# A change to a kernel

A Trainium2 kernel in raw Bass. Each change is traced through the code before it is run; then its result is given, and at the end why.

## The inputs

From the reference program:

~~~python
kernel_name = 'mk_gps_d2_gnn_r8_ede1a0'
~~~

The reference program's inputs, by name, type and shape:

~~~text
x: float32 [384, 1024]
src: int32 [12288]
dst: int32 [12288]
edge_type_5: int32 [12288]
L0_gnn_edge_type_weights: float32 [4]
L0_gnn_wq: float32 [1024, 1024]
L0_gnn_bq: float32 [1024]
L0_gnn_wk: float32 [1024, 1024]
L0_gnn_bk: float32 [1024]
L0_gnn_wv: float32 [1024, 1024]
L0_gnn_bv: float32 [1024]
L0_gnn_wiq: float32 [1024, 1024]
L0_gnn_biq: float32 [1024]
L0_gnn_wik: float32 [1024, 1024]
L0_gnn_bik: float32 [1024]
L0_gnn_wiv: float32 [1024, 1024]
L0_gnn_biv: float32 [1024]
L0_gnn_wo: float32 [1024, 1024]
L0_gnn_bo: float32 [1024]
L0_mix_beta: float32 [16]
L0_mix_Wq: float32 [1024, 1024]
L0_mix_bq: float32 [1024]
L0_mix_Wk: float32 [1024, 1024]
L0_mix_bk: float32 [1024]
L0_mix_Wv: float32 [1024, 1024]
L0_mix_bv: float32 [1024]
L0_mix_Wo: float32 [1024, 1024]
L0_mix_bo: float32 [1024]
L0_ffn_wqkv: float32 [24, 1024]
L0_ffn_w1: float32 [8, 704, 1024]
L0_ffn_w2: float32 [8, 1024, 352]
L1_gnn_W: float32 [1024, 1024]
L1_gnn_a: float32 [1, 2048]
L1_mix_W_Q: float32 [1024, 1024]
L1_mix_W_K: float32 [1024, 1024]
L1_mix_W_V: float32 [1024, 1024]
L1_mix_W_fc: float32 [1024, 1024]
L1_mix_gamma: float32 [1024]
L1_mix_beta: float32 [1024]
L1_ffn_centroids: float32 [8, 1024]
L1_ffn_w1: float32 [8, 1024, 512]
L1_ffn_b1: float32 [8, 512]
L1_ffn_w2: float32 [8, 512, 1024]
L1_ffn_b2: float32 [8, 1024]
L1_ffn_gamma: float32 [8, 1024]
L1_ffn_beta: float32 [8, 1024]
~~~

## The kernel

This version passes the check below. Parts that the changes do not touch are left out, as marked.

~~~python
from contextlib import ExitStack
import numpy as np
import concourse.bass as bass
from concourse import mybir
F32 = mybir.dt.float32
F16 = mybir.dt.float16
BF16 = mybir.dt.bfloat16
I32 = mybir.dt.int32
U32 = mybir.dt.uint32
ALU = mybir.AluOpType
ACT = mybir.ActivationFunctionType
AX = mybir.AxisListType
P = 128
N = 384
NB = N // P
D = 1024
KB = D // P
# ... lines 18 to 21 left out
GT_ = 8
# ... lines 23 to 26 left out
NE = 8
F1 = 512
FB1 = F1 // P
SLOTS = 8
EPS = 1e-5
# ... lines 32 to 34 left out
CH_O = CH_B + 24
CH_L1 = CH_O + 16
CH_F1 = CH_L1 + 40
CHUNKS = CH_F1 + 64
UPW = 2 * 2 * F0
CAP = 128
LAST = F0 - 2 * P
ROUNDS = NB - 1
HC = CAP // 2
# ... lines 44 to 51 left out
C_GAM = 112
C_BET = 176
C_EW = 240
NCOLS = 244
TP0 = 2 * NB
T_A = TP0
T_B = T_A + 48
T_O = T_B + 16
T_LN2 = T_O
# ... lines 61 to 66 stand in the diff
PR_NUM = PR_KV + 8
EW, GL, G2, ZE, EL, AF = range(1, 7)
MIXED, ALBC, AFF = range(1, 4)
DIAG, CETS = range(1, 3)
class RouteSems:
    def __init__(self, sem, tag):
        self.assigned = sem(tag + "assigned")
        self.ranked = sem(tag + "ranked")
        self.flagged = sem(tag + "flagged")
        self.slots = sem(tag + "slots")
        self.listed = sem(tag + "listed")
        self.rows_known = sem(tag + "rows_known")
# ... lines 79 to 82 left out
class PassSems:
    def __init__(self, sem, tag, kind, over):
        self.gathered = sem(tag + "gathered")
        self.weights = over and sem(tag + "weights")
        self.xt_ready = sem(tag + "xt_ready")
        self.xt_done = sem(tag + "xt_done")
# ... lines 89 to 100 left out
        self.eng, self.sem, self.n, self.off = eng, sem, 0, 0
# ... lines 102 to 110 left out
def program(nc, x, stream, c32, c16, cols_d, edges_d, erows_d, up0_d, dn0_d, wqkv_d, cent_d,
            bo_g, bo_m, a_lr, gam_d, bet_d, b2_d,
            xs, ys, yo, keys_d, w_lo, w_hi, n_lo, n_hi, out):
    with ExitStack() as ctx:
        def sb(name, shape, dt=F32):
            return ctx.enter_context(nc.sbuf_tensor(name, shape, dt))
        def sem(name):
            return ctx.enter_context(nc.semaphore(name))
        ring = sb("ring", [P, SLOTS, 1024])
        xr = sb("xr", [P, NB, D])
        xn = sb("xn", [P, NB, D])
        xnT = sb("xnT", [P, KB, N])
        Y = sb("Y", [P, 6, KB * N])
        G = sb("G", [P, 9216])
        mask = sb("mask", [P, NB, N])
        CT = sb("CT", [P, NB, N])
        rows = sb("rows", [P, 2, D])
        k32 = sb("k32", [P, c32.shape[1]])
        k16 = sb("k16", [P, c16.shape[1]], F16)
        cols = sb("cols", [P, NCOLS])
        scale = sb("scale", [P, 64])
# ... lines 132 to 148 left out
        cent = sb("cent", [P, KB, NE])
# ... lines 150 to 152 left out
        mv = sb("mv", [P, NB, 2])
        ve = sb("ve", [P, NB])
# ... lines 155 to 157 left out
        rstd = sb("rstd", [P, NB])
# ... lines 159 to 165 left out
        bank = [ctx.enter_context(nc.psum_tensor(f"bank{i}", [P, 512], F32)) for i in range(8)]
        ident = k32[:, 0:128]
        bdx = k32[:, 128:258]
        bd = k32[:, 128:256]
        later = k32[:, 258:386]
        ones = k32[:, 386:514]
        iota8 = k32[:, 514:538].rearrange("p (b e) -> p b e", b=NB)
        ebase = k32[:, 538:562]
        beyond = k32[:, 562:563]
        same = k32[:, 563:691]
        hbase = k32[:, 691:715]
        iota = k16[:, 0:384]
# ... lines 178 to 183 stand in the diff
            return Y[:, s, :].rearrange("p (k n) -> p k n", k=KB)
        def YN(s):
            return Y[:, s, :].rearrange("p (b d) -> p b d", b=NB)
        landed = [sem(f"landed{r}") for r in range(SLOTS)]
        chunk_used = sem("chunk_used")
# ... lines 189 to 193 left out
        dn_in = sem("dn_in")
        dn_last = sem("dn_last")
        xs_stored = sem("xs_stored")
        back_in = [sem(f"back_in{b}") for b in range(NB)]
        R0, R1 = RouteSems(sem, "r0_"), RouteSems(sem, "r1_")
        M0, M1s = PassSems(sem, "m0_", 0, False), PassSems(sem, "m1_", 1, False)
        O0, O1 = PassSems(sem, "o0_", 0, True), PassSems(sem, "o1_", 1, True)
        l1_rows_in = sem("l1_rows_in")
        b2_in = sem("b2_in")
        ostep = [sem("o0_step"), sem("o1_step")]
        dstep = sem("dstep")
        astep = sem("astep")
        gstep = sem("gstep")
        var_ready = sem("var_ready")
# ... lines 208 to 210 left out
        pe_output = sem("pe_output")
        pe_input = sem("pe_input")
        xn_ready = sem("xn_ready")
# ... lines 214 to 244 left out
        block_done = sem("block_done")
# ... lines 246 to 249 left out
        product_taken = sem("product_taken")
        zf_done = sem("zf_done")
        xh_ready = sem("xh_ready")
# ... lines 253 to 263 left out
        S = G[:, 0:4 * NB * N].rearrange("p (u b n) -> p u b n", u=4, b=NB)
        PT = G[:, 4608:4608 + 4 * NB * N].rearrange("p (u b n) -> p u b n", u=4, b=NB)
        XgT = [Y[:, a, o:o + 1024].rearrange("p (k n) -> p k n", k=KB) for a, o in ((0, 0), (2, 1024))]
        Xg = Y[:, 0, 1024:2048]
# ... lines 268 to 270 left out
        hT = Y[:, 1, 1920:2432].rearrange("p (f n) -> p f n", f=4)
        ringf = ring[:].rearrange("p r n -> p (r n)")
        dnb = Y[0:LAST, 2, 0:1024]
        dnb_over = G[0:LAST, 8192:9216]
        slot = Y[:, 5, 0:1536].bitcast(F16).rearrange("p (b e n) -> p b e n", b=NB, e=NE)
# ... lines 276 to 281 stand in the diff
        CET = G[:, 1040:1040 + NB * N].rearrange("p (b n) -> p b n", b=NB)
        eT = G[:, 2304:2304 + NB * N].rearrange("p (b n) -> p b n", b=NB)
        dg = G[:, 3456:3456 + NB * P].rearrange("p (b n) -> p b n", b=NB)
        rden = Y[:, 3, 0:2 * N].rearrange("p (q n) -> p q n", q=2)
        rsm = G[:, 3860:3860 + NB]
        rsi = G[:, 3864:3864 + NB]
        a_l = Y[:, 5, 0:1024]
        a_r = Y[:, 5, 1024:2048]
        prod = Y[:, 5, 2048:3072]
        b2row = Y[:, 5, 2048:3072]
# ... lines 292 to 301 stand in the diff
        def _(sp):
            for b in range(NB):
                sp.dma_start(xr[:, b, :], x[b * P:(b + 1) * P, :]).then_inc(x_in[b], 16)
            def load(r, c):
                sp.dma_start(ring[:, r, :], stream[c]).then_inc(landed[r], 16)
# ... lines 307 to 314 left out
            def load_keys(layer):
                for q in range(2):
                    sp.dma_start(rows[:, q, :].rearrange("p (t n) -> p t n", t=GT_),
                                 keys_d[bass.ds((layer + HG * q) * GT_, GT_), :].unsqueeze(0)
                                 .to_broadcast([P, GT_, P])).then_inc(key_rows_in, 16)
            def next_chunk(g, r):
                sp.wait_ge(chunk_used, 8 * g - 7 + r)
                load(r, 8 * g + r)
# ... lines 323 to 337 left out
            def load_dn(e):
                sp.dma_start(ringf[:, 6144:8192].rearrange("p (k n) -> p k n", k=2),
                             dn0_d[e, 0:2 * P, :].rearrange("(k p) n -> p k n", p=P)).then_inc(dn_in, 16)
                sp.dma_start(dnb, dn0_d[e, 2 * P:F0, :]).then_inc(dn_in, 16)
            for j in range(4):
                sp.wait_ge(chunk_used, CH_L1 - 8 + ((j + 1) * UPW - 1) // 1024 + 1)
                load_up(0, j)
            sp.wait_ge(chunk_used, CH_L1)
# ... lines 346 to 350 left out
            def next_up(e):
                for j in range(4):
                    sp.wait_ge(M0.up_used, 4 * e - 3 + j)
                    load_up(e, j)
            next_up(1)
            with sp.Fori(2, NE) as e:
                next_up(e)
                sp.wait_ge(M0.dn_used, e - 1)
                load_dn(e - 1)
            sp.wait_ge(M0.up_used, 4 * NE)
            for b in range(NB):
                sp.wait_ge(back_in[b], 32)
            for r in range(6):
                load(r, CH_L1 + r)
# ... lines 365 to 377 stand in the diff
                    sp.wait_ge(quarter_in[r], 16 * NE + 32 * i)
                sp.dma_start(w2_of[i][r], stream[CH_F1 + 16 * i + 8 + r]).then_inc(quarter_in[r % 4], 16)
            def load_b2(i):
# ... lines 381 to 400 stand in the diff
                    sp.wait_ge(M1s.up_used, 4 * i - 7 + j)
                    for r in (j, 4 + j):
                        load_w1(i, r)
            for i in range(1, PAIRS):
                if i < PAIRS - 1:
                    for j in range(4):
                        sp.wait_ge(M1s.dn_used, 4 * i - 3 + j)
# ... lines 408 to 411 left out
                sp.wait_ge(M1s.y_done, i)
# ... lines 413 to 418 left out
        def _(pool):
# ... lines 420 to 463 left out
            pool.wait_ge(xn_ready, NB)
            for b in range(NB):
                pool.tensor_tensor(xr[:, b, :], xr[:, b, :], rows[:, 0, :], ALU.add).then_inc(bias_added, 1)
            pool.wait_ge(bias_added, NB)
            pool.dma_start(rows[:, 0, :], gam_d.to_broadcast([P, D])).then_inc(l1_rows_in, 16)
            pool.dma_start(rows[:, 1, :], bet_d.to_broadcast([P, D])).then_inc(l1_rows_in, 16)
            def gather(dst, src, col, done):
# ... lines 471 to 483 stand in the diff
                for b in range(NB):
                    for c in range(choices):
                        gather(back[:, c * NB + b, :], ys, 8 + c * NB + b, back_in[b])
            def overflow(R, S, kind, choices, rounds, last):
                for v in range(rounds * NE):
# ... lines 489 to 491 left out
                    if kind == 0:
                        for j in range(4):
                            pool.dma_start(G[:, j * UPW:(j + 1) * UPW], up0_d[e, j]).then_inc(S.weights, 16)
# ... lines 495 to 498 left out
                    else:
                        for r in range(SLOTS):
                            c = CH_F1 + 16 * (e // 2) + 8 * (r // 4) + 4 * (e % 2) + r % 4
                            pool.dma_start(G[:, r * 1024:(r + 1) * 1024], stream[c]).then_inc(S.weights, 16)
                        pool.dma_start(b2row, b2_d[e].to_broadcast([P, D])).then_inc(S.weights, 16)
# ... lines 504 to 527 left out
        def _(act):
# ... lines 529 to 534 left out
            def store_block(src, b):
                act.dma_start(xs[b * P:(b + 1) * P, :], src[:, b, :]).then_inc(xs_stored, 16)
            def seed(n, b=0, z=NB):
                act.wait_ge(var_ready, n + 1)
                act.activation(lnv[:, b:z], ve[:, b:z], ACT.Sqrt).then_inc(rstd_seed, 1)
# ... lines 540 to 560 left out
            def evict_T(layer, m):
                if isinstance(layer, int):
                    dst = Y[:, layer, m * N:(m + 1) * N]
                    sc = scale[:, layer * 8 + m:layer * 8 + m + 1]
                    bi = sbias[:, layer * 8 + m:layer * 8 + m + 1]
                else:
                    dst = Y[:, bass.ds(layer, 1), m * N:(m + 1) * N].rearrange("p a n -> p (a n)")
# ... lines 568 to 592 left out
            with act.Fori(0, 2) as j:
                for m in range(KB):
                    act.wait_ge(chunk_used, CH_B + 8 * j + m + 1)
                    act.activation(Y[:, bass.ds(j, 1), m * N:(m + 1) * N].rearrange("p a n -> p (a n)"),
                                   bank[m % 2][:, 0:N], ACT.Identity,
                                   bias=sbias[:, bass.ds(j * 8 + 48 + m, 1)],
                                   scale=scale[:, bass.ds(j * 8 + 48 + m, 1)]).then_inc(t_evicted, 1)
# ... lines 600 to 643 left out
            def rows_T(S, v, kind, e, buf=0):
                for i in range(2):
# ... lines 646 to 649 left out
                    else:
                        for k in range(4):
                            g = 8 * e + 4 * i + k
                            last = act.activation(XgT[buf][:, 4 * i + k, :], bank[i][:, k * P:(k + 1) * P], ACT.Identity,
                                                  scale=cols[:, bass.ds(g + C_GAM, 1)],
                                                  bias=cols[:, bass.ds(g + C_BET, 1)])
                    last.then_inc(S.xt_done, 1)
            def act_hidden(S, v, kind, e):
# ... lines 658 to 660 left out
                else:
                    act.wait_ge(S.ht_ready, v + 1)
                    for f in range(FB1):
                        last = act.activation(hT[:, f, :], bank[4][:, f * P:(f + 1) * P], ACT.Relu,
                                              bias=cols[:, bass.ds(4 * e + C_B1 + f, 1)])
                    last.then_inc(S.ht_done, 1)
            def output(S, v, kind, rows_out, free):
# ... lines 668 to 675 left out
                act.dma_start(rows_out[bass.ds(v * CAP, CAP), :], Yb).then_inc(S.y_stored, 16)
            def act_experts(S):
# ... lines 678 to 688 left out
                with act.Fori(1, NE // 2 - 1) as i:
                    for q in range(2):
                        turn(2 * i + q, q)
                turn(NE - 2, 0)
                turn(NE - 1, 1, last=True)
                output(S, NE - 1, 0, ys, True)
            def pair_rows_T(i):
# ... lines 696 to 707 stand in the diff
                for f in range(FB1):
                    for a in range(2):
                        g = C_B1 + 4 * (2 * i + a) + f
                        last = act.activation(hT[:, f, a * HC:(a + 1) * HC],
                                              bank[4][:, f * P + a * HC:f * P + (a + 1) * HC], ACT.Relu,
                                              bias=cols[:, g:g + 1])
                last.then_inc(M1s.ht_done, 1)
# ... lines 715 to 743 left out
            for half in range(2):
                act.wait_ge(chunk_used, CH_L1 + 16 + 4 * half + 4)
# ... lines 746 to 748 left out
                                   ACT.Copy).then_inc(hkv_done, 1)
            act.wait_ge(act_input, EL)
            act.activation(Y[:, 5, :], Y[:, 5, :], ACT.Exp).then_inc(act_output, 1)
# ... lines 752 to 769 stand in the diff
            act_overflow(R1, O1, 1, 1, ROUNDS1)
        @block.tensor
        def _(pe):
            def turn_block(base, normed_before, b):
                pe.wait_ge(xn_ready, normed_before + b + 1)
                for i in range(2):
                    pe.wait_ge(t_evicted, base + 2 * b + i - 1)
                    for k in range(4):
                        last = pe.transpose(bank[i][:, k * P:(k + 1) * P],
                                            xn[:, b, (4 * i + k) * P:(4 * i + k + 1) * P], ident)
                    last.then_inc(tp_ready, 1)
            def logits(base, W, n, b):
                pe.wait_ge(t_evicted, base + 2 * b + 2)
                for k in range(KB):
                    last = pe.matmul(bank[2][:, b * n:(b + 1) * n], xtok(k, b), W[:, k, :],
# ... lines 785 to 796 stand in the diff
                        last.then_inc(chunk_used, 1)
                if b < NB - 1 and stop:
                    last.then_inc(block_done, 1)
            def chunk_T(r, rhs, free, arrived, to):
                pe.wait_ge(landed[r], arrived)
# ... lines 802 to 805 left out
                last.then_inc(chunk_used, 1)
            def chunk_N(r, lhs, k0, half, arrived, start, stop, before=None):
                pe.wait_ge(landed[r], arrived)
                for k in range(2):
                    for b in range(NB):
                        if before:
                            before(k, b)
                        last = pe.matmul(bank[2 + 3 * half + b][:], lhs(k0 + k, b),
                                         ring[:, r, k * 512:(k + 1) * 512],
                                         start=(start and k == 0), stop=(stop and k == 1), skip_group_check=True)
                last.then_inc(chunk_used, 1)
            def layer_N(g, lhs, arrived, wait_half):
# ... lines 818 to 822 left out
            def tok(area):
                v = YT(area)
                return lambda k, b: v[:, k, b * P:(b + 1) * P]
            def xtok(k, b):
                return xnT[:, k, b * P:(b + 1) * P]
            def first_keys():
                pe.wait_ge(edges_ready, 2)
                for g in range(2):
                    for t in range(GT_):
                        dst = bank[4 + 2 * g + t // 4][:, (t % 4) * P:(t % 4 + 1) * P]
# ... lines 833 to 930 left out
            arrived = 16 * (CH_O // 8 + 2)
            pe.wait_ge(biases_and_gates_in, 64)
            for b in range(NB):
# ... lines 934 to 937 left out
                if b:
                    if b == 1:
                        pe.wait_ge(x1_done, NB)
                    logits(T_LN2, wqkv, 3 * NE, b - 1)
# ... lines 942 to 955 stand in the diff
                    pe.wait_ge(R.slots, e + 1 if turns == NE else min(e, 1) + 1)
                    for b in range(NB):
                        last = pe.matmul(bank[3 if e == 0 else 4][:, e:e + 1], of(b, e), token[:, b:b + 1],
# ... lines 959 to 961 left out
            def turn_rows(S, v, first=False):
                pe.wait_ge(S.gathered, 16 * v + 16)
                if not first:
                    pe.wait_ge(S.xt_done, 2 * v)
                for i in range(2):
# ... lines 967 to 969 left out
                    last.then_inc(S.xt_ready, 1)
            def up(S, v, kind, W, arrived, buf=0):
                pe.wait_ge(S.xt_done, 2 * v + 2)
# ... lines 973 to 1076 left out
            def arr(g):
                return lambda r: 16 * (CH_L1 // 8 + g + 1)
# ... lines 1079 to 1102 left out
            for a in range(8):
                if a == 0:
                    pe.wait_ge(product_taken, 1)
                if a >= 2:
                    pe.wait_ge(product_taken, PR_KV + a - 1)
# ... lines 1108 to 1111 left out
            def attend(a):
                pe.wait_ge(t_evicted, T_Q + a + 1)
                if a < 2:
                    pe.wait_ge(product_taken, PR_KV)
                else:
                    pe.wait_ge(product_taken, PR_NUM + a - 1)
# ... lines 1118 to 1120 left out
            for m in range(KB):
                if m == 0:
                    pe.wait_ge(product_taken, PR_NUM)
                chunk_T(m, lambda k: xnT[:, k, :], T_Q + m - 1, arr(3)(m), m % 2)
# ... lines 1125 to 1153 stand in the diff
                                             XgT[i % 2][:, 2 * j + k, a * HC:(a + 1) * HC], w1_of[i][4 * a + j][:, k * 512:(k + 1) * 512],
                                             start=(j == 0 and k == 0), stop=(j == 3 and k == 1),
                                             skip_group_check=True)
                    last.then_inc(M1s.up_used, 1)
            def down_pair(i):
                pe.wait_ge(M1s.ht_done, i + 1)
                if i:
                    pe.wait_ge(M1s.y_done, i)
                for kk in range(2):
                    for half in range(2):
                        j = 2 * kk + half
                        pe.wait_ge(quarter_in[j], 16 * NE + 32 * i + 32)
                        for k in range(2):
                            for a in range(2):
                                last = pe.matmul(bank[5 + half][a * HC:(a + 1) * HC, :],
                                                 hT[:, 2 * kk + k, a * HC:(a + 1) * HC],
                                                 w2_of[i][4 * a + j][:, k * 512:(k + 1) * 512],
# ... lines 1171 to 1189 stand in the diff
                    down_pair(i - 1)
                if i + 2 < PAIRS:
                    turn_pair_rows(i + 2)
                turn_hidden(M1s, i, 1)
# ... lines 1194 to 1196 left out
        def _(v):
            step = Chain(v, dstep)
            tt, ts, stt = v.tensor_tensor, v.tensor_scalar, v.scalar_tensor_tensor
            def half_stats(src, b, half):
                return v.bn_stats(st[:, b, 6 * half:6 * half + 6], src[:, b, half * 512:(half + 1) * 512])
            def aggregate(b):
# ... lines 1203 to 1208 stand in the diff
                if z == b + 1:
                    step(stt(nwt[:, b:z], rs0[:, b:z], rs0[:, b:z], ve[:, b:z], ALU.mult, ALU.mult))
                else:
                    step(tt(nwt[:, b:z], rs0[:, b:z], rs0[:, b:z], ALU.mult))
                    step(tt(nwt[:, b:z], nwt[:, b:z], ve[:, b:z], ALU.mult))
                step(ts(nwt[:, b:z], nwt[:, b:z], -0.5, 1.5, ALU.mult, ALU.add))
                step(tt(rstd[:, b:z], rs0[:, b:z], nwt[:, b:z], ALU.mult))
            def rstds(n, src, waits=None):
                for b in range(NB):
                    if waits:
                        waits(b)
                    half_stats(src, b, 0)
                    step(half_stats(src, b, 1))
                    aggregate(b)
                rstd_of(n)
# ... lines 1224 to 1226 left out
            def normalise(dst, src, done):
                for b in range(NB):
                    normalise_block(dst, src, b, done)
            rstds(0, xr, lambda b: v.wait_ge(x_in[b], 16))
# ... lines 1231 to 1256 left out
            def dedup(layer, q):
# ... lines 1258 to 1270 left out
                g8 = bass.ds(group * 8, GT_)
# ... lines 1272 to 1325 left out
            def read_scores(g):
# ... lines 1327 to 1329 left out
                for a in range(2):
# ... lines 1331 to 1333 left out
                    v.tensor_tensor_reduce(out=S[:, u, b, :], in0=bank[2 * (g % 2) + a][:, 0:N], in1=mask[:, b, :],
                                           scale=-1.0, scalar=3e38, op0=ALU.add, op1=ALU.min,
# ... lines 1336 to 1380 left out
            def small(a, n):
                return w[:, a:a + n]
# ... lines 1383 to 1393 left out
            m1, m2, i1, dlt = small(3, 3), small(6, 3), small(9, 3), small(0, 3)
            eq = small(96, 24)
            eq3 = eq.rearrange("p (b e) -> p b e", b=NB)
            oh1 = small(120, 24).rearrange("p (b e) -> p b e", b=NB)
            oh2 = small(144, 24).rearrange("p (b e) -> p b e", b=NB)
            def bc(t, n=NE):
                return t.unsqueeze(2).to_broadcast([P, NB, n])
            def first_max(l3, mx, dst, i1=i1):
                step(v.tensor_reduce(mx, l3, AX.X, ALU.max))
# ... lines 1403 to 1410 stand in the diff
            dest, kept, sc, sco = small(768, 6), small(774, 6), small(780, 6), small(786, 6)
            cmax = small(792, 1)
            def b3(t):
# ... lines 1414 to 1431 stand in the diff
                    for e in range(1, NE):
                        one_hot_slots(e, posm).then_inc(R.slots, 1)
                else:
                    half_slots(2, NE).then_inc(R.slots, 1)
                v.wait_ge(R.listed, 2)
                n = NE if R is R0 else PAIRS
                v.tensor_copy(idx[:, 1:n], bank[4][:, 1:n]).then_inc(R.rows_known, 1)
                step(ts(cmax, cmax, float(cap), None, ALU.is_gt))
                layer = 0 if R is R0 else 1
                v.tensor_copy(flag[:, layer:layer + 1], cmax).then_inc(R.flagged, 1)
            def rows_back(oh, rows_, c, score, out_):
                step(tt(b3(ohk), oh, b3(inr), ALU.mult))
                step(tt(t24, ohk, rows_, ALU.mult))
                step(v.tensor_reduce(kept[:, 3 * c:3 * c + 3], b3(ohk), AX.X, ALU.add))
                step(v.tensor_reduce(dest[:, 3 * c:3 * c + 3], b3(t24), AX.X, ALU.add))
# ... lines 1447 to 1453 stand in the diff
                step(ts(inr, rank, float(cap), None, ALU.is_lt))
                for c in range(len(ohs)):
                    rows_back(ohs[c], rowid, c, ss[c], sc)
# ... lines 1457 to 1477 left out
                last.then_inc(S.y_done, 1)
            def v_experts():
                with v.Fori(0, NE) as e:
# ... lines 1481 to 1493 stand in the diff
                chain = Chain(v, ostep[layer])
                ohs, ss = [oh1, oh2][:choices], [m1, m2][:choices]
                with v.If(over > 0):
# ... lines 1497 to 1532 left out
                    for m in range(n):
# ... lines 1534 to 1536 left out
                        stt(xr[:, b, :], Xg, sco[:, m:m + 1], xr[:, b, :], ALU.mult, ALU.add).then_inc(S.turn, 1)
                    v.wait_ge(S.turn, rounds * NE + n + 1)
            v.wait_ge(pe_output, MIXED)
# ... lines 1540 to 1546 left out
            tt(pr3, pr3, m24.unsqueeze(2).to_broadcast([P, 24, NE]), ALU.subtract).then_inc(act_input, 1)
# ... lines 1548 to 1552 left out
            step(v.tensor_reduce(l24, pr3, AX.X, ALU.add))
            step(v.reciprocal(s24, s24))
            step(tt(lg, l24, s24, ALU.mult))
# ... lines 1556 to 1562 stand in the diff
            step(ts(m1, dlt, 1.0, None, ALU.add))
            step(v.reciprocal(m1, m1))
            step(tt(m2, dlt, m1, ALU.mult))
            scores(R0, [oh1, oh2], [m1, m2], CAP, ebase)
# ... lines 1567 to 1608 left out
            for half in range(2):
                for b in range(NB):
                    v.wait_ge(product_ready, 3 * half + b + 1)
                    ts(t_[:, b, half * 512:(half + 1) * 512], bank[2 + 3 * half + b][:], rsi[:, b:b + 1], None,
                       ALU.mult).then_inc(product_taken, 1)
            v.wait_ge(product_taken, PR_KV)
            ts(Y[:, 5, :], Y[:, 4, :], 0.0, None, ALU.min).then_inc(act_input, 1)
            for a in range(8):
                v.wait_ge(product_ready, PR_KV + a + 1)
                tt(kvbd[:, a, :], bank[a % 2][:, 0:P], bd, ALU.mult)
                ts(ksbd[:, a, :], bd, bank[a % 2][:, P:P + 1], None, ALU.mult).then_inc(product_taken, 1)
# ... lines 1620 to 1622 left out
            step(stt(xf, Y[:, 5, :], -1.0, xf, ALU.add, ALU.add))
            for a in range(8):
                v.wait_ge(product_ready, PR_NUM + a + 1)
                r_ = rden[:, a % 2, :]
# ... lines 1627 to 1665 stand in the diff
            step(v.tensor_reduce(m1, gat3, AX.X, ALU.add))
            scores(R1, [oh1], [m1], HC, hbase)
            v_pairs()
            v.wait_ge(feats_added, NB)
            v_overflow(R1, O1, 1, 1, 1, HC, ROUNDS1, 40)
            for b in range(NB):
                v.wait_ge(back_in[b], 48)
                stt(xr[:, b, :], back[:, b, :], sc[:, b:b + 1], xr[:, b, :], ALU.mult, ALU.add).then_inc(y_ready, 1)
# ... lines 1674 to 1682 left out
def weight_stream(I):
# ... lines 1684 to 1694 left out
    stream = np.concatenate(parts)
    assert stream.shape[0] == CHUNKS
    return stream
def constants():
    f = np.float32
    part, col = np.arange(P)[:, None], np.arange(P)[None, :]
    ident = (part == col).astype(f)
    bd = (part // DH == col // DH).astype(f)
    headcol = (part // DH == np.arange(2)[None, :]).astype(f)
    later = (col > part).astype(f)
    iota8 = np.tile(np.arange(NE, dtype=f) + 100, (P, NB))
    beyond = (TABLE + part).astype(f)
    same = later + f(2.0 ** -8)
# ... lines 1708 to 1714 stand in the diff
    from concourse.bass_utils import run_bass_kernel_spmd as run
    I = {k: np.asarray(a) for k, a in inputs.items()}
    c32, c16 = constants()
    def col(a, m=KB):
        return a.reshape(m, P).T
    cols = np.concatenate(
# ... lines 1721 to 1750 left out
~~~

## The check

Each version is built for the chip and then run in the instruction-level simulator with its race detector on. The run must end, and the outputs must be finite and agree with the reference within bounds. A version can fail by a data race, a semaphore race, a deadlock, NaN or inf, wrong values, a read of memory that it has not written, or a refusal by the build. The simulator fills memory that was never written with NaN and refuses most reads of bytes that still belong to an earlier tile. The race detector takes semaphore waits and drains, with what follows from them, as order. Queue order serves between TensorE's matmuls and transposes, except in the row-tile case below; on another engine it does not order a compute instruction's write after an earlier compute instruction's read, whatever the distance. It also counts as data races, when nothing orders them, two engines on one PSUM bank and 32-partition quadrant, reads included; two matmuls from different row tiles of one tiling mode into one bank and quadrant; and two Pool instructions in which different Q7 cores both read or both write the same 16 partitions, the cores being counted from each operand's start partition. A wait on an engine's compute instruction covers its earlier compute instructions. Most reads of SBUF or PSUM bytes last written under another tensor's name are refused, padding included.

## Change 1, to the kernel above

~~~diff
--- before.py
+++ after.py
@@ -61,6 +61,7 @@
 T_LN3 = T_LN2 + 2 * NB
 T_Q = T_LN3 + 2 * NB
 T_FE = T_Q + 8
+D_FC = NB - 1
 N_K = 2 * NB
 N_V = N_K + 2 * NB
 PR_KV = 2 * NB
@@ -178,6 +179,8 @@
         id16 = k16[:, 384:512]
         id384 = k16[:, 512:640]
         token = k16[:, 640:643]
+        later16 = k16[:, 644:772]
+        ones16 = k16[:, 772:900]
         def pair_banks(i):
             return ((0, 1), (3, 7))[i % 2]
         def YT(s):
@@ -276,6 +279,7 @@
         hslot = Y[:, 5, 0:768].bitcast(F16).rearrange("p (b e n) -> p b e n", b=NB, e=NE)
         back = Y[:, 3:5, :].rearrange("p a (c d) -> p (a c) d", c=NB)
         w = Y[:, 1, :]
+        A16 = w[:, 800:812].bitcast(F16).rearrange("p (b e) -> p b e", b=NB)
         kvbd = G[:, 0:1024].rearrange("p (a c) -> p a c", a=8)
         ksbd = G[:, 7776:8800].rearrange("p (a c) -> p a c", a=8)
         V1 = G[:, 4608:4608 + NB * 1040].rearrange("p (b a c) -> p b a c", b=NB, a=8)
@@ -292,10 +296,12 @@
         def thirds(t):
             return [t[:, i * 1024:(i + 1) * 1024] for i in range(3)]
         flat = [t[:].rearrange("p a n -> p (a n)") for t in (mask, CT, xnT)]
-        w1_even = [ring[:, r, :] for r in range(SLOTS)]
-        w2_even = [G[:, r * 1024:(r + 1) * 1024] for r in range(SLOTS)]
-        w1_odd = thirds(Y[:, 4, :]) + [flat[0][:, 0:1024], flat[1][:, 0:1024]] + thirds(flat[2])
-        w2_odd = thirds(Y[:, 3, :]) + [rows[:, 0, :], rows[:, 1, :], Y[:, 5, 1024:2048]] + thirds(Y[:, 2, :])[0::2]
+        g8 = [G[:, r * 1024:(r + 1) * 1024] for r in range(9)]
+        w1_even = thirds(Y[:, 4, :]) + [flat[0][:, 0:1024], flat[1][:, 0:1024], Y[:, 5, 1024:2048], g8[1], g8[2]]
+        w2_even = g8[3:7] + [rows[:, 1, :], g8[0], g8[7], rows[:, 0, :]]
+        w1_odd = [ring[:, r, :] for r in range(SLOTS)]
+        w2_odd = thirds(Y[:, 3, :]) + thirds(flat[2]) + thirds(Y[:, 2, :])[0::2]
+        Xgs = [Xg, g8[8]]
         w1_of, w2_of = [w1_even, w1_odd] * 2, [w2_even, w2_odd] * 2
         block = ctx.enter_context(nc.Block())
         @block.sync
@@ -365,13 +371,14 @@
             sp.wait_ge(M0.dn_used, NE - 1)
             for r in range(6, 8):
                 load(r, CH_L1 + r)
-            with sp.Fori(CH_L1 // 8 + 1, CH_F1 // 8 + 1) as g:
+            with sp.Fori(CH_L1 // 8 + 1, CH_F1 // 8 - 1) as g:
                 for r in range(SLOTS):
-                    sp.wait_ge(chunk_used, 8 * g - 7 + r)
-                    load(r, 8 * g + r)
+                    next_chunk(g, r)
+            def load_first_w1(r):
+                sp.dma_start(w1_of[0][r], stream[CH_F1 + r]).then_inc(dn_in, 16)
             def load_w1(i, r):
-                if i:
-                    sp.wait_ge(landed[r], 16 * (CH_F1 // 8 + i))
+                if i > 1:
+                    sp.wait_ge(landed[r], 16 * (CH_F1 // 8 + i - 1))
                 sp.dma_start(w1_of[i][r], stream[CH_F1 + 16 * i + r]).then_inc(landed[r], 16)
             def load_w2(i, r):
                 if i and r < 4:
@@ -381,20 +388,29 @@
                 for a in range(2):
                     sp.dma_start(b2row[a * HC:(a + 1) * HC, :], b2_d[2 * i + a].to_broadcast([HC, D]))\
                         .then_inc(b2_in, 16)
+            for r in range(SLOTS):
+                next_chunk(CH_F1 // 8 - 1, r)
+                if r == 3:
+                    sp.wait_ge(product_taken, PR_NUM + 1)
+                if r >= 3:
+                    for n in range(2 * r - 6, 2 * r - 4):
+                        if n < SLOTS:
+                            load_first_w1(n)
+                        else:
+                            load_w2(0, n - SLOTS)
+            for r in range(2, 5):
+                load_w2(0, r)
             sp.wait_ge(product_taken, PR_NUM + 8)
-            for r in range(SLOTS):
+            for r in range(5, 7):
                 load_w2(0, r)
             load_b2(0)
-            for r in range(5):
+            for r in range(SLOTS):
+                sp.wait_ge(chunk_used, CH_F1 - 7 + r)
                 load_w1(1, r)
             sp.wait_ge(xn_ready, 4 * NB)
-            for r in range(6):
-                load_w2(1, r)
-            sp.wait_ge(pe_output, AFF)
-            for r in range(5, 8):
-                load_w1(1, r)
-            sp.wait_ge(xs_stored, 96)
-            for r in range(6, 8):
+            load_w2(0, 7)
+            sp.wait_ge(M1s.gathered, 32)
+            for r in range(SLOTS):
                 load_w2(1, r)
             for i in range(2, PAIRS):
                 for j in range(4):
@@ -471,13 +487,15 @@
                 pool.indirect_dma_start(dst, None, src, bass.IndirectOffsetOnAxis(ap=idx[:, col:col + 1], axis=0))\
                     .then_inc(done, 16)
             def experts(R, S, turns):
+                places = [Xg] if S is M0 else Xgs
+                n = len(places)
                 for e in range(turns):
                     pool.wait_ge(R.rows_known, 1 if e == 0 else 2)
                     if e == 0:
                         pool.wait_ge(xs_stored, 48 if S is M0 else 96)
-                    else:
-                        pool.wait_ge(S.xt_ready, 2 * e)
-                    gather(Xg, xs, e, S.gathered)
+                    elif e >= n:
+                        pool.wait_ge(S.xt_ready, 2 * (e - n + 1))
+                    gather(places[e % n], xs, e, S.gathered)
             def give_back(R, S, choices, turns):
                 pool.wait_ge(R.dest_known, 1)
                 pool.wait_ge(S.y_stored, 16 * turns)
@@ -696,12 +714,10 @@
                 for h in range(2):
                     act.wait_ge(M1s.xt_ready, 2 * i + h + 1)
                     for k in range(4):
-                        for a in range(2):
-                            g = 8 * (2 * i + a) + 4 * h + k
-                            last = act.activation(XgT[i % 2][:, 4 * h + k, a * HC:(a + 1) * HC],
-                                                  bank[pair_banks(i)[h]][:, k * P + a * HC:k * P + (a + 1) * HC], ACT.Identity,
-                                                  scale=cols[:, C_GAM + g:C_GAM + g + 1],
-                                                  bias=cols[:, C_BET + g:C_BET + g + 1])
+                        g = 16 * i + 4 * h + k
+                        last = act.activation(XgT[i % 2][:, 4 * h + k, 0:HC], bank[pair_banks(i)[h]][:, k * P:k * P + HC],
+                                              ACT.Identity, scale=cols[:, C_GAM + g:C_GAM + g + 1],
+                                              bias=cols[:, C_BET + g:C_BET + g + 1])
                     last.then_inc(M1s.xt_done, 1)
             def pair_hidden(i):
                 act.wait_ge(M1s.ht_ready, i + 1)
@@ -752,18 +768,21 @@
             for m in range(KB):
                 act.wait_ge(chunk_used, CH_L1 + 24 + m + 1)
                 act.activation(YT(1)[:, m, :], bank[m % 2][:, 0:N], ACT.Sigmoid).then_inc(t_evicted, 1)
-            for n, b in ((7, 0), (8, 0), (9, 1)):
-                seed(n, b, b + 1)
+            def three_seeds(b):
+                for n in range(7 + 3 * b, 10 + 3 * b):
+                    seed(n, b, b + 1)
+            def store_features(b):
+                act.wait_ge(xh_ready, b + 1)
+                store_block(YN(3), b)
+            three_seeds(0)
+            store_features(0)
             evict_block(TP0 + 4 * NB, 0)
-            seed(10, 1, 2)
+            three_seeds(1)
+            store_features(1)
             evict_block(TP0 + 4 * NB, 1)
-            seed(11, 2, 3)
-            seed(12, 2, 3)
+            three_seeds(2)
             evict_block(TP0 + 4 * NB, 2)
-            seed(13)
-            for b in range(NB):
-                act.wait_ge(xh_ready, b + 1)
-                store_block(YN(2), b)
+            store_features(2)
             act.wait_ge(act_input, AF)
             act.activation(w[:, 24:48], w[:, 216:240], ACT.Sigmoid).then_inc(act_output, 1)
             act_pairs()
@@ -785,12 +804,12 @@
                                      start=(k == 0), stop=(k == KB - 1))
                 if b == NB - 1:
                     last.then_inc(pe_output, 1)
-            def block_rows(b, slots, lhs, arrived, start, stop):
+            def block_rows(b, slots, lhs, arrived, start, stop, half=1):
                 for r in slots:
                     if b == 0:
                         pe.wait_ge(landed[r], arrived)
                     for k in range(2):
-                        last = pe.matmul(bank[5 + b][:], lhs(2 * (r % 4) + k, b), ring[:, r, k * 512:(k + 1) * 512],
+                        last = pe.matmul(bank[2 + 3 * half + b][:], lhs(2 * (r % 4) + k, b), ring[:, r, k * 512:(k + 1) * 512],
                                          start=(start and r == slots[0] and k == 0),
                                          stop=(stop and r == slots[-1] and k == 1), skip_group_check=True)
                     if b == NB - 1:
@@ -942,14 +961,13 @@
             turn_block(T_LN2, NB, NB - 1)
             logits(T_LN2, wqkv, 3 * NE, NB - 1)
             def rank_rows(R):
-                A = w[:, 168:192].rearrange("p (b e) -> p b e", b=NB)
                 pe.wait_ge(R.assigned, 1)
                 for b in range(NB):
                     for a in range(b + 1):
-                        pe.matmul(bank[2][:, 96 + b * 8:96 + b * 8 + 8], later if a == b else ones, A[:, a, :],
+                        pe.matmul(bank[2][:, 96 + b * 8:96 + b * 8 + 8], later16 if a == b else ones16, A16[:, a, :],
                                   start=(a == 0), stop=(a == b))
                 for a in range(NB):
-                    last = pe.matmul(bank[2][:, 120:128], ones, A[:, a, :], start=(a == 0), stop=(a == NB - 1))
+                    last = pe.matmul(bank[2][:, 120:128], ones16, A16[:, a, :], start=(a == 0), stop=(a == NB - 1))
                 last.then_inc(R.ranked, 1)
             def list_rows(R, turns, of):
                 for e in range(turns):
@@ -1125,29 +1143,56 @@
                 if m:
                     attend(m - 1)
             attend(7)
-            def fc_first(k, b):
-                if k == 0 and b == 2:
-                    pe.wait_ge(product_taken, PR_NUM + 7)
-            for kk in range(4):
-                if kk == 3:
-                    pe.wait_ge(product_taken, PR_NUM + 8)
-                chunk_N(kk, tok(2), 2 * kk, 0, arr(4)(kk), kk == 0, kk == 3, fc_first if kk == 0 else None)
-            for b in range(NB):
-                block_rows(b, range(4, 8), tok(2), arr(4)(4), True, True)
-            for b in range(NB):
+            def attended(k):
+                return tok(2)(k, 0)
+            def fc_first_block(half):
+                for r in range(4 * half, 4 * half + 4):
+                    pe.wait_ge(landed[r], arr(4)(r))
+                    if half == 0:
+                        pe.wait_ge(product_taken, PR_NUM + 2 * r + 2)
+                    for k in range(2):
+                        last = pe.matmul(bank[2 + 3 * half][:], attended(2 * (r % 4) + k), ring[:, r, k * 512:(k + 1) * 512],
+                                         start=(r % 4 == 0 and k == 0), stop=(r % 4 == 3 and k == 1))
+                last.then_inc(block_done, 1)
+            def fc_block(b, half):
+                block_rows(b, range(4 * half, 4 * half + 4), tok(2), 0, True, True, half)
+            for half in range(2):
+                fc_first_block(half)
+            for half in range(2):
+                fc_block(1, half)
+            turn_block(T_FE, 3 * NB, 0)
+            fc_block(2, 0)
+            pe.wait_ge(zf_done, 2)
+            logits(T_FE, cent, NE, 0)
+            fc_block(2, 1)
+            for b in range(1, NB):
                 turn_block(T_FE, 3 * NB, b)
-                if b == 0:
-                    pe.wait_ge(zf_done, NB)
                 logits(T_FE, cent, NE, b)
             rank_rows(R1)
             list_rows(R1, PAIRS, lambda b, i: hslot[:, b, 2 * i:2 * i + 2, :].rearrange("p e n -> p (e n)"))
+            def turn_pair_rows(i):
+                pe.wait_ge(M1s.gathered, 16 * i + 16)
+                if i == 1:
+                    pe.wait_ge(R1.rows_known, 2)
+                if i >= 2:
+                    pe.wait_ge(M1s.xt_done, 4 * i - 4)
+                for h in range(2):
+                    for k in range(4):
+                        last = pe.transpose(bank[pair_banks(i)[h]][:, k * P:(k + 1) * P],
+                                            Xgs[i % 2][:, (4 * h + k) * P:(4 * h + k + 1) * P], ident)
+                    last.then_inc(M1s.xt_ready, 1)
             def up_pair(i):
-                pe.wait_ge(M1s.xt_done, 2 * i + 2)
+                pe.wait_ge(M1s.xt_done, 4 * i + 4)
                 if i:
                     pe.wait_ge(M1s.h_ready, i)
                 for j in range(4):
-                    for r in (j, 4 + j):
-                        pe.wait_ge(landed[r], 16 * (CH_F1 // 8 + i + 1))
+                    if i == 0 and j == 2:
+                        turn_pair_rows(1)
+                    if i:
+                        for r in (j, 4 + j):
+                            pe.wait_ge(landed[r], 16 * (CH_F1 // 8 + i))
+                    elif j == 0:
+                        pe.wait_ge(dn_in, 32 * (NE - 1) + 16 * SLOTS)
                     for k in range(2):
                         for a in range(2):
                             last = pe.matmul(bank[2][a * HC:(a + 1) * HC, :],
@@ -1171,19 +1216,7 @@
                                                  start=(kk == 0 and k == 0), stop=(kk == 1 and k == 1),
                                                  skip_group_check=True)
                         last.then_inc(M1s.dn_used, 1)
-            def turn_pair_rows(i):
-                pe.wait_ge(M1s.gathered, 16 * i + 16)
-                if i == 1:
-                    pe.wait_ge(R1.rows_known, 2)
-                if i >= 2:
-                    pe.wait_ge(M1s.xt_done, 2 * i - 2)
-                for h in range(2):
-                    for k in range(4):
-                        last = pe.transpose(bank[pair_banks(i)[h]][:, k * P:(k + 1) * P],
-                                            Xg[:, (4 * h + k) * P:(4 * h + k + 1) * P], ident)
-                    last.then_inc(M1s.xt_ready, 1)
             turn_pair_rows(0)
-            turn_pair_rows(1)
             for i in range(PAIRS):
                 up_pair(i)
                 if i:
@@ -1203,6 +1236,8 @@
                 step(v.bn_aggr(mv[:, b, :], st[:, b, :]))
             def rstd_of(n, b=0, z=NB):
                 ts(ve[:, b:z], mv[:, b:z, 1], EPS, None, ALU.add).then_inc(var_ready, 1)
+                rstd_from(n, b, z)
+            def rstd_from(n, b, z):
                 v.wait_ge(var_ready, n + 1)
                 v.wait_ge(rstd_seed, n + 1)
                 step(v.reciprocal(rs0[:, b:z], lnv[:, b:z]))
@@ -1403,8 +1438,7 @@
                 step(tt(eq3, l3, bc(mx), ALU.is_equal))
                 step(stt(eq, eq, -100.0, k32[:, 514:538], ALU.mult, ALU.add))
                 step(v.tensor_reduce(i1, eq3, AX.X, ALU.min))
-                step(ts(i1, i1, 100.0, None, ALU.add))
-                step(tt(dst, iota8, bc(i1), ALU.is_equal))
+                step(stt(dst, iota8, -100.0, bc(i1), ALU.add, ALU.is_equal))
             A3 = small(168, 24).rearrange("p (b e) -> p b e", b=NB)
             rank, posm, posr, rowid = small(600, 24), small(624, 24), small(648, 24), small(672, 24)
             inr, ohk, t24 = small(696, 24), small(720, 24), small(744, 24)
@@ -1414,18 +1448,17 @@
                 return t.rearrange("p (b e) -> p b e", b=NB)
             def one_hot_slots(e, where):
                 for b in range(NB):
-                    last = ts(slot[:, b, e, :], iota[:, 0:CAP], where[:, b * 8 + e:b * 8 + e + 1], None, ALU.is_equal)
+                    last = ts(slot[:, b, e, :], iota[:, 1:CAP + 1], where[:, b * 8 + e:b * 8 + e + 1], None, ALU.is_equal)
                 return last
             def route(R, cap):
                 v.wait_ge(R.ranked, 1)
-                v.tensor_reduce(cmax, bank[2][:, 120:128], AX.X, ALU.max)
-                step(v.tensor_copy(rank, bank[2][:, 96:120]))
-                step(stt(posm, rank, 1.0, small(168, 24), ALU.add, ALU.mult))
-                step(ts(posm, posm, -1.0, None, ALU.add))
+                step(stt(posm, bank[2][:, 96:120], 1.0, small(168, 24), ALU.add, ALU.mult))
                 if R is R0:
                     one_hot_slots(0, posm).then_inc(R.slots, 1)
                 else:
                     half_slots(0, 2).then_inc(R.slots, 1)
+                v.tensor_copy(rank, bank[2][:, 96:120])
+                v.tensor_reduce(cmax, bank[2][:, 120:128], AX.X, ALU.max)
                 v.wait_ge(R.listed, 1)
                 v.tensor_copy(idx[:, 0:1], bank[3][:, 0:1]).then_inc(R.rows_known, 1)
                 if R is R0:
@@ -1447,7 +1480,7 @@
                 step(tt(out_[:, 3 * c:3 * c + 3], kept[:, 3 * c:3 * c + 3], score, ALU.mult))
             def half_slots(a, z):
                 return tt(hslot[:, :, a:z, :],
-                          iota[:, 0:HC].unsqueeze(1).unsqueeze(1).to_broadcast([P, NB, z - a, HC]),
+                          iota[:, 1:HC + 1].unsqueeze(1).unsqueeze(1).to_broadcast([P, NB, z - a, HC]),
                           b3(posm)[:, :, a:z].unsqueeze(3).to_broadcast([P, NB, z - a, HC]), ALU.is_equal)
             def scores(R, ohs, ss, cap, base):
                 step(tt(rowid, rank, base, ALU.add))
@@ -1481,13 +1514,26 @@
                     step.enter(e, 1)
                     v_hidden(M0, e, 0, step)
                     step.leave(NE)
+            def v_rows_T(i):
+                for h in range(2):
+                    v.wait_ge(M1s.xt_ready, 2 * i + h + 1)
+                    for k in range(4):
+                        g = 16 * i + 8 + 4 * h + k
+                        last = ts(XgT[i % 2][:, 4 * h + k, HC:P], bank[pair_banks(i)[h]][:, k * P + HC:(k + 1) * P],
+                                  cols[:, C_GAM + g:C_GAM + g + 1], cols[:, C_BET + g:C_BET + g + 1], ALU.mult, ALU.add)
+                    last.then_inc(M1s.xt_done, 1)
             def v_pairs():
                 def b2_arrived(i):
                     v.wait_ge(b2_in, 32 * i + 32)
+                for i in range(2):
+                    v_rows_T(i)
                 v_hidden(M1s, 0, 1, step)
+                v_rows_T(2)
                 for i in range(1, PAIRS):
                     v_hidden(M1s, i, 1, step)
                     v_output(M1s, i - 1, b2_arrived, i > 1)
+                    if i == 1:
+                        v_rows_T(3)
                 v_output(M1s, PAIRS - 1, b2_arrived, True)
             def v_overflow(R, S, kind, layer, choices, cap, rounds, over_col):
                 over = v.value_load(flag[0:1, layer:layer + 1])
@@ -1556,7 +1602,8 @@
             first_max(lg3, m1, oh1)
             step(stt(lg3, oh1, -3e38, lg3, ALU.mult, ALU.add))
             first_max(lg3, m2, oh2)
-            tt(A3, oh1, oh2, ALU.add).then_inc(R0.assigned, 1)
+            tt(A16, oh1, oh2, ALU.add).then_inc(R0.assigned, 1)
+            step(tt(A3, oh1, oh2, ALU.add))
             tt(dlt, m2, m1, ALU.subtract).then_inc(act_input, 1)
             route(R0, CAP)
             v.wait_ge(act_output, G2)
@@ -1627,39 +1674,39 @@
                 step(ts(r_, bank[5 + 2 * (a % 2)][:, 0:N], 1e-8, None, ALU.add))
                 step(v.reciprocal(r_, r_))
                 tt(YT(2)[:, a, :], bank[4 + 2 * (a % 2)][:, 0:N], r_, ALU.mult).then_inc(product_taken, 1)
-            z3 = YN(3)
-            v.wait_ge(chunk_used, CH_L1 + 32 + 4)
-            for b in range(NB):
-                tt(z3[:, b, 0:512], bank[2 + b][:], xn[:, b, 0:512], ALU.add).then_inc(zf_done, 1)
-            for b in range(NB):
-                v.wait_ge(zf_done, b + 1)
-                half_stats(z3, b, 0)
-            for b in range(NB):
-                if b < NB - 1:
-                    v.wait_ge(block_done, NB + b)
-                else:
-                    v.wait_ge(chunk_used, CH_L1 + 40)
-                tt(z3[:, b, 512:1024], bank[5 + b][:], xn[:, b, 512:1024], ALU.add).then_inc(zf_done, 1)
-                v.wait_ge(zf_done, NB + b + 1)
-                step(half_stats(z3, b, 1))
+            z3, xh = YN(3), YN(3)
+            for b in range(NB):
+                for half in range(2):
+                    if b < NB - 1:
+                        v.wait_ge(block_done, D_FC + 2 * b + half + 1)
+                    else:
+                        v.wait_ge(chunk_used, CH_L1 + 36 + 4 * half)
+                    o = slice(half * 512, (half + 1) * 512)
+                    tt(z3[:, b, o], bank[2 + 3 * half + b][:], xn[:, b, o], ALU.add).then_inc(zf_done, 1)
+                    v.wait_ge(zf_done, 2 * b + half + 1)
+                    step(half_stats(z3, b, half))
                 aggregate(b)
-                rstd_of(7 + 2 * b, b, b + 1)
+                ts(ve[:, b:b + 1], mv[:, b:b + 1, 1], EPS, None, ALU.add).then_inc(var_ready, 1)
                 step(stt(z3[:, b, :], z3[:, b, :], mv[:, b, 0:1], rows[:, 0, :], ALU.subtract, ALU.mult))
+                rstd_from(7 + 3 * b, b, b + 1)
                 step(stt(xr[:, b, :], z3[:, b, :], rstd[:, b:b + 1], xr[:, b, :], ALU.mult, ALU.add))
                 half_stats(xr, b, 0)
                 step(half_stats(xr, b, 1))
                 aggregate(b)
-                rstd_of(8 + 2 * b, b, b + 1)
+                rstd_of(8 + 3 * b, b, b + 1)
                 normalise_block(xn, xr, b, xn_ready)
-            v.wait_ge(xn_ready, 4 * NB)
-            rstds(13, xn)
-            normalise(YN(2), xn, xh_ready)
+                step(stt(ve[:, b:b + 1], rstd[:, b:b + 1], rstd[:, b:b + 1], mv[:, b, 1:2], ALU.mult, ALU.mult))
+                ts(ve[:, b:b + 1], ve[:, b:b + 1], EPS, None, ALU.add).then_inc(var_ready, 1)
+                rstd_from(9 + 3 * b, b, b + 1)
+                v.wait_ge(xn_ready, 3 * NB + b + 1)
+                ts(xh[:, b, :], xn[:, b, :], rstd[:, b:b + 1], None, ALU.mult).then_inc(xh_ready, 1)
             v.wait_ge(pe_output, AFF)
             v.tensor_copy(small(216, 24), bank[2][:, 0:24]).then_inc(act_input, 1)
             v.wait_ge(act_input, AF)
             aff = small(216, 24).rearrange("p (b e) -> p b e", b=NB)
             first_max(aff, small(204, 3), oh1)
-            v.tensor_copy(A3, oh1).then_inc(R1.assigned, 1)
+            v.tensor_copy(A16, oh1).then_inc(R1.assigned, 1)
+            step(v.tensor_copy(A3, oh1))
             route(R1, HC)
             v.wait_ge(act_output, AF)
             step(tt(gat, small(120, 24), small(24, 24), ALU.mult))
@@ -1708,7 +1755,8 @@
     ebase = np.tile(np.arange(NE, dtype=f) * CAP, (P, NB))
     c32 = np.concatenate([ident, bd, headcol, later, np.ones((P, P), f), iota8, ebase, beyond, same, ebase / 2], 1)
     token = np.arange(N).reshape(NB, P).T
-    c16 = np.concatenate([np.tile(np.arange(N), (P, 1)), ident, ident * N, token], 1).astype(np.float16)
+    c16 = np.concatenate([np.tile(np.arange(N), (P, 1)), ident, ident * N, token, np.zeros((P, 1)), later,
+                          np.ones((P, P))], 1).astype(np.float16)
     return c32, c16
 def kernel(**inputs):
     import concourse.bacc as bacc
~~~

### Trace

1. Inventory, in diff order.
- `D_FC = 2`; `later16` and `ones16` are k16[644:772] and k16[772:900]; `A16` is Y1[800:812] as F16.
- Weight places are redrawn. Pairs 0 and 2 take w1 from Y4, mask, CT, Y5[1024:2048], g8[1:3], and w2 from g8[3:7], rows and g8[0], g8[7]. Pairs 1 and 3 take w1 from the ring, and w2 from Y3, xnT and two thirds of Y2. `Xgs` adds g8[8].
- SP: the last FC chunks are interleaved with first w1 loads on `dn_in`; waits on `product_taken`, `chunk_used`, `xn_ready`, `M1s.gathered`.
- Pool: two gather places.
- ACT: `pair_rows_T` keeps only columns 0:HC; features are stored per block from YN(3); three seeds per block.
- PE: `block_rows` gets `half`; fp16 ranking; FC by block; `turn_pair_rows(1)` moves into `up_pair(0)`; `xt_done` waits become 4i+4 and 4i-4.
- DVE: `rstd_from`, shorter `first_max`, iota from 1, a reordered `route`, new `v_rows_T`, per-block FE chain, xh in Y3.
- Host: c16 grows by 257 columns.

2. Constants. c16 is 384+128+128+3 = 643, plus a zero column = 644, plus 128 = 772, plus 128 = 900. The slices match and all values are exact in fp16. Both matmul operands are fp16. SBUF growth is 514 bytes per partition; the total cannot be formed from the printed lines.

3. Routing values. `posm` is now (rank+1)*A, so an unassigned row gives 0, and `iota[:, 1:CAP + 1]` runs 1..128, so 0 never matches. `first_max` compares iota8-100 with i1 = e. Is `cmax` read too early, with no `step` after its reduce? The reduce precedes the later slots increment; PE waits for `R.slots`, then raises `R.listed` to 2, which DVE awaits before `step(ts(cmax, ...))`. Closed. For bank 2, the rank and cmax reads precede the idx copy that raises `rows_known`, and `up_pair(0)` writes bank 2 only after the gather.

4. `A16` and `A3`. `A16` raises `assigned`; `A3` follows under `step`, before `posm` reads small(168, 24). Whether hidden code uses w[800:812] is not visible.

5. FC counts. `block_done` holds 2 beforehand. Blocks 0 and 1 raise it to 3, 4, 5, 6, and DVE waits for D_FC+2b+half+1 = 3, 4, 5, 6. Block 2 raises `chunk_used` to CH_L1+36 and CH_L1+40, as awaited. Banks are 2, 5; 3, 6; 4, 7. Attention used 4..7, released by `PR_NUM + 2 * r + 2` at r = 3, which is PR_NUM+8. `logits(T_FE, cent, NE, 0)` overwrites bank 2 after `zf_done` 2. These close.

6. FE chain. Seeds are 7,8,9 / 10,11,12 / 13,14,15, and each block raises `var_ready` three times. Could PE and ACT lock each other? PE turns block 0 after xn_ready 3*NB+1; ACT seeds block 0, stores after xh_ready 1, then evicts; DVE needs only FC blocks already issued. Block 2 then follows. No cycle. `rstd` is rewritten after `normalise_block` reads it, but `step(stt(ve...))` comes between and its wait covers the earlier read. z3 and xh share Y3, and the last z3 read is stepped.

7. SP loads. For r = 3..7, n covers 0,1 / 2,3 / 4,5 / 6,7 / 8,9, so eight w1 chunks and w2 chunks 0 and 1. `dn_in` ends at 32*7+128, the value PE awaits. Ring landings: the FC group leaves 16*(CH_F1//8), and pair 1 adds 16, matching `16 * (CH_F1 // 8 + i)`. kvbd (g8[0]) and ksbd (g8[7] and g8[8]) are replaced only after PR_NUM+8 or by the later gather. rows[:, 0] waits for xn_ready 12. rows[:, 1] is loaded after only PR_NUM+1; its last reader is in lines left out, so that stays open. Y3 and xnT wait for gathered 32, which implies xs_stored 96 and finished logits.

8. Gathers. Turn 2 waits for xt_ready 2 and turn 3 for 4, so each place has been transposed before reuse.

9. Pair row eviction. ACT runs `act.wait_ge(M1s.xt_ready, 2 * i + h + 1)` and reads `bank[pair_banks(i)[h]][:, k * P:k * P + HC]`. DVE runs `v.wait_ge(M1s.xt_ready, 2 * i + h + 1)` and reads `bank[pair_banks(i)[h]][:, k * P + HC:(k + 1) * P]`. At i=0, h=0 both wait for 1 and read bank 0, all 128 partitions: ACT columns 0..63 and DVE columns 64..127 of each group. At h=1 both wait for 2 and read bank 1. At i=1 the banks are 3 and 7; i=3 repeats them. Is there an order between the two? ACT raises `xt_done`, but DVE never waits on it in `v_rows_T`; DVE raises `xt_done` too, and `pair_rows_T` waits only for `xt_ready`. Both are released by the same transpose. Disjoint columns do not help: the Trainium skill's PSUM page states that ScalarE and VectorE on one bank and quadrant at once raise a collision, read against read and different columns included. The check counts exactly this pair.

10. Could earlier work order them? Before `v_rows_T(0)` DVE performs `scores(R1, ...)`; before `pair_rows_T(0)` ACT performs the sigmoid raising act_output to AF, which DVE awaits. That orders older ACT work before DVE, not the pair evictions. In the printed body of `pair_rows_T` no wait depends on DVE's eviction. The finding stands.

11. Operand legality in `v_rows_T`: one PSUM input, [P,1] fp32 scalars from cols, an SBUF output. Legal. The affine is unchanged: g = 16i+8+4h+k is expert 2i+1. `xt_done` gains 4 per pair, matching 4i+4. Whether ACT's pair 2 increments can overtake DVE's pair 1 increments in the count of 8 depends on the order in `act_pairs`, which is left out.

12. Weighing. Counts, routing arithmetic and the FE chain hold. The open places (rows[:, 1], the xt_done mixture) rest on unseen lines. The ACT and DVE reads of bank 0 in pair 0 are unordered on every schedule, and that comes before any possible mixture at pair 1. The forecast is a data race reported as a PSUM bank conflict at the first pair's eviction.

Verdict before the run: it fails with a data race (chance of passing: 4 in 100).

### Result

The version failed with a semaphore race.

~~~text
SemaphoreRace: PE (I-5367) waits for semaphore $156 m1_gathered >= 16, which can be met by Pool (I-1695) (incremented it to 16) and also by Pool (I-1699) (incremented it to 32): on hardware the wait may pass after either.
~~~

## Trying a fix

PE's `M1s.gathered` wait for 16 guards pair 0. `elif e >= n` lets gather 1 (the increment to 32) start while gather 0 is unfinished, and step 8 checked only reuse. Each DMA adds 16 in parts, so parts of both can fill the count. Gather 2, held by `xt_ready` 2 alone, threatens the waits for 32 likewise. Each gather must follow the previous count; two places stay. `xt_done` mixes two producers alike: ACT pair 0 (2) and DVE pairs 0 to 2 (6) make 8 without ACT pair 1. Step 9's bank reads are also unordered. DVE counts on `xh_ready`, which ends at NB; ACT waits there before each bank, and PE counts only ACT, which then covers both.

~~~diff
--- before.py
+++ after.py
@@ -496,4 +496,6 @@
                     elif e >= n:
                         pool.wait_ge(S.xt_ready, 2 * (e - n + 1))
+                    if e:
+                        pool.wait_ge(S.gathered, 16 * e)
                     gather(places[e % n], xs, e, S.gathered)
             def give_back(R, S, choices, turns):
@@ -714,4 +716,5 @@
                 for h in range(2):
                     act.wait_ge(M1s.xt_ready, 2 * i + h + 1)
+                    act.wait_ge(xh_ready, NB + 2 * i + h + 1)
                     for k in range(4):
                         g = 16 * i + 4 * h + k
@@ -1176,5 +1179,5 @@
                     pe.wait_ge(R1.rows_known, 2)
                 if i >= 2:
-                    pe.wait_ge(M1s.xt_done, 4 * i - 4)
+                    pe.wait_ge(M1s.xt_done, 2 * i - 2)
                 for h in range(2):
                     for k in range(4):
@@ -1183,5 +1186,5 @@
                     last.then_inc(M1s.xt_ready, 1)
             def up_pair(i):
-                pe.wait_ge(M1s.xt_done, 4 * i + 4)
+                pe.wait_ge(M1s.xt_done, 2 * i + 2)
                 if i:
                     pe.wait_ge(M1s.h_ready, i)
@@ -1522,5 +1525,5 @@
                         last = ts(XgT[i % 2][:, 4 * h + k, HC:P], bank[pair_banks(i)[h]][:, k * P + HC:(k + 1) * P],
                                   cols[:, C_GAM + g:C_GAM + g + 1], cols[:, C_BET + g:C_BET + g + 1], ALU.mult, ALU.add)
-                    last.then_inc(M1s.xt_done, 1)
+                    last.then_inc(xh_ready, 1)
             def v_pairs():
                 def b2_arrived(i):
~~~

Gather e now starts only after 16*e has arrived, so its increments follow those that PE and SP count. ACT reads each pair bank after DVE, and its own count of two per pair releases PE for both. DVE waits only for PE before its reads, so no cycle appears in the printed order. Risks are a left-out use of `xh_ready`, the early loads over `rows[:, 1]` and Y4, and other unseen readers. A pass is somewhat likelier than not. Chance of passing: 66 in 100.

The patched version passed the check.

The pass confirms the patch as a whole, which was not run on a chip. It cures the fault: gather increments now follow those counted. Given up is the overlap of each pair gather with the next, as well as of the two engines inside one bank; separate semaphores would keep the gathers parallel. In layer 0 the new Pool wait is redundant. That `xh_ready` ends at `NB`, and that eight can be reached on `xt_done`, rests partly on left-out lines. No run tested the bank and `xt_done` hunks alone.

## Why change 1 failed

A wait for a count identifies the finished transfer only if every other increment is ordered after that wait or after the increments it counted. The Trainium skill's DMA page says the same of two DMAs in flight that share one semaphore. The kernel before had that order: its second gather waited for `S.xt_ready` 2, which PE raises only after passing its wait for the first. On a chip PE could transpose stale rows (not run).

The trace in hindsight. Step 8 is true as far as it goes, but it stops short. "each place has been transposed before reuse" tests only the bytes of `Xgs` and turns 2 and 3. Turn 1, which lost its wait for `S.xt_ready`, was never asked which increments could meet PE's count; `elif e >= n:` beside the removed `else:` showed it. Step 7 draws a sound conclusion from gathered 32, because even gather 0 starts only after `xs_stored` 96, but that count would not prove two finished gathers.

Step 9's bank conflict is a sound reading of the printed code and the skill's collision rule. No run reported it, and the patched version orders those reads as well, so the pass does not settle whether the check would have named it. It lies later: the transposes that release the reads stand behind PE's faulty wait. Step 12 therefore ranked it wrongly as first, and its statement that the counts hold is false for `gathered`. The mixture on `xt_done` that step 11 left open is gone too, since that semaphore now counts ACT alone for these pairs.

To carry over. When a change double-buffers a DMA destination and drops the wait between two transfers, check the completion semaphore as well as the buffer: two transfers in flight on one semaphore make a wait for the first count unsafe.
